# A change to a kernel

A Trainium2 kernel in raw Bass. Each change is traced through the code before it is run; then its result is given, and at the end why.

## The inputs

From the reference program:

~~~python
kernel_name = 'mk_xattn_ffn_d1_seqx_r4_336b1c'
~~~

The reference program's inputs, by name, type and shape:

~~~text
x: float32 [8, 256, 256]
ctx_1024: float32 [8, 256, 256]
L0_xattn_W_q: float32 [256, 256]
L0_xattn_W_k: float32 [256, 256]
L0_xattn_W_v: float32 [256, 256]
L0_xattn_b_v: float32 [256]
L0_xattn_W_o: float32 [256, 256]
L0_xattn_b_o: float32 [256]
L0_ffn_wg: float32 [256, 8]
L0_ffn_w1: float32 [8, 256, 1024]
L0_ffn_b1: float32 [8, 1024]
L0_ffn_w2: float32 [8, 1024, 256]
L0_ffn_b2: float32 [8, 256]
~~~

## The kernel

This version passes the check below. Parts that the changes do not touch are left out, as marked.

~~~python
from contextlib import ExitStack
import concourse.bass as bass
from concourse import mybir
P = 128
F32 = mybir.dt.float32
F32R = mybir.dt.float32r
BF16 = mybir.dt.bfloat16
I32 = mybir.dt.int32
U32 = mybir.dt.uint32
ALU = mybir.AluOpType
ACT = mybir.ActivationFunctionType
AX_X = mybir.AxisListType.X
HEADS = 16
HD = 16
HPG = 4
GROUPS = HEADS // HPG
VW = 32
# ... lines 18 to 23 stand in the diff
def wait_alone(eng, started, semaphore, value):
    if not isinstance(value, int):
        value = eng.to_reg(value)
    eng.wait_ge(started, 1)
    eng.wait_ge(semaphore, value)
def attention(nc, sem, sb, persist, x, ctx_in, Wq, Wk, Wv, bv, Wo, bo, wg, w1, b1, w2, b2, xn_rows, out):
    B, S, D = x.shape
    x_all, ident, dl_all, expert_all, ps = (persist[k] for k in ("x_all", "ident", "dl_all", "expert_all", "ps"))
    raw1, raw2, b1_sb, b2_bc = (persist[k] for k in ("raw1", "raw2", "b1_sb", "b2_bc"))
    tri, onesb, carry = (persist[k] for k in ("tri", "onesb", "carry"))
# ... lines 34 to 42 stand in the diff
    bv_bc = sb("bv_bc", [P, D], F32)
    bo_bc = sb("bo_bc", [P, D], F32)
    wg_sb = sb("wg_sb", [P, 2, EXPERTS], F32)
    identb = sb("identb", [P, P], BF16)
    mask0 = sb("mask0", [P, HPG, P], BF16)
    mask1 = sb("mask1", [P, 2, P], BF16)
    half = sb("half", [P, 2], F32)
    c_sb = sb("c_sb", [P, 2, D], F32)
# ... lines 51 to 62 stand in the diff
    cT_lo = sb("cT_lo", [P, 2, S], F32R)
    q_hi = sb("q_hi", [P, 2, S], F32R)
    q_lo = sb("q_lo", [P, 2, S], F32R)
    k_hi = sb("k_hi", [P, 2, S], F32R)
    k_lo = sb("k_lo", [P, 2, S], F32R)
    Qs = [sb(f"Qs{q}", [ROWS + 2, HEADS, S], F32R) for q in range(2)]
    Ks = [sb(f"Ks{q}", [ROWS + 2, HEADS, S], F32R) for q in range(2)]
    V = [sb(f"V{q}", [P, 2, HEADS, VW], F32) for q in range(2)]
    nm = sb("nm", [P, 2, HEADS], F32)
    nm_s = sb("nm_s", [P, 2, 2, HEADS], F32R)
    nmT = sb("nmT", [2 * HEADS, S], F32)
    PT = [sb(f"PT{g}", [P, HPG * (S + P)], F32) for g in range(2)]
    OT = sb("OT", [P, GROUPS, S], F32)
    rec = sb("rec", [P, 2, HEADS], F32)
    attn = sb("attn", [P, 2, HEADS, HD], F32)
    aT_hi = sb("aT_hi", [P, 2, S], F32R)
    aT_lo = sb("aT_lo", [P, 2, S], F32R)
    x2n = sb("x2n", [P, 2, D], F32)
    x2T = sb("x2T", [P, 2, S], F32)
    lg = sb("lg", [P, 2, EXPERTS], F32)
    top8 = sb("top8", [P, 2, 8], F32)
    idx8 = sb("idx8", [P, 2, 8], U32)
    x0_loaded, x_loaded = sem("x0_loaded"), sem("x_loaded")
    ctx_loaded = sem("ctx_loaded")
    wqkvo_loaded = [sem(f"w{n}_loaded") for n in "qkvo"]
    small_loaded = sem("small_loaded")
    const_tmp, const_ready, ones_ready = sem("const_tmp"), sem("const_ready"), sem("ones_ready")
    w_hi_ready, w_lo_ready = sem("w_hi_ready"), sem("w_lo_ready")
    ln1_stats, ln1_pow, xn_ready, xbo_ready = sem("ln1_stats"), sem("ln1_pow"), sem("xn_ready"), sem("xbo_ready")
    tx_done, tc_done = sem("tx_done"), sem("tc_done")
    xT_hi_ready, xT_lo_ready = sem("xT_hi_ready"), sem("xT_lo_ready")
    cT_hi_ready, cT_lo_ready = sem("cT_hi_ready"), sem("cT_lo_ready")
    q_done, k_done, v_done = sem("q_done"), sem("k_done"), sem("v_done")
    q_hi_ready, q_lo_ready = sem("q_hi_ready"), sem("q_lo_ready")
    k_hi_ready, k_lo_ready = sem("k_hi_ready"), sem("k_lo_ready")
    v_ready = sem("v_ready")
    q_stacked, k_stacked, max_stacked = sem("q_stacked"), sem("k_stacked"), sem("max_stacked")
    a_done, max_done, nm_ready, nmT_done, nmT_ready = (sem(n) for n in ("a_done", "max_done", "nm_ready", "nmT_done", "nmT_ready"))
    b_done, exp_done, mask_done, av_done, ot_ready = (sem(n) for n in ("b_done", "exp_done", "mask_done", "av_done", "ot_ready"))
    ott_done, rec_ready, norm_done = sem("ott_done"), sem("rec_ready"), sem("norm_done")
    at_done, aT_hi_ready, aT_lo_ready, op_done = sem("at_done"), sem("aT_hi_ready"), sem("aT_lo_ready"), sem("op_done")
    x2_ready, ln2_stats, ln2_pow, x2n_ready, x2n_stored = (sem(n) for n in ("x2_ready", "ln2_stats", "ln2_pow", "x2n_ready", "x2n_stored"))
    x2t_done, x2T_ready, rt_done, lg_ready, top_ready, top_used = (sem(n) for n in ("x2t_done", "x2T_ready", "rt_done", "lg_ready", "top_ready", "top_used"))
# ... lines 106 to 110 left out
    def steps(eng, step):
        step(-2, 0, max_part=False, score_part=False, out_part=False)
        step(-1, 1, score_part=False, out_part=False)
        step(0, 0, out_part=False)
        with eng.Fori(0, (B - 4) // 2) as it:
            step(2 * it + 1, 1)
            step(2 * it + 2, 0)
        step(B - 3, (B - 3) % 2)
# ... lines 119 to 124 stand in the diff
        if n >= 2:
            return [(dst[:, n].rearrange("p a b -> p (a b)"), w_raw[:, n].rearrange("p a b -> p (a b)"))]
        out = []
        for k in range(2):
            src = w_raw[:, n, k, :].rearrange("p (h f d) -> p f d h", f=2, d=HD)
            to = dst[:, n, k, :].rearrange("p (f d h) -> p f d h", f=2, d=HD)
            out += [(to[:, f], src[:, f]) for f in range(2)]
        return out
    block = nc.Block()
    with block:
        @block.sync
        def _(sp):
            sp.dma_start(x_all[:, 0:2, :], x_tiles[:, 0:2, :]).then_inc(x0_loaded, 16)
            sp.dma_start(c_sb[:, :, :], ctx_tiles[0]).then_inc(ctx_loaded, 16)
            sp.dma_start(w_raw[:, 0], Wq.rearrange("(k p) n -> p k n", p=P)).then_inc(wqkvo_loaded[0], 16)
# ... lines 140 to 146 left out
            def step(s, q, proj_part=True, max_part=True, score_part=True, out_part=True):
# ... lines 148 to 154 left out
                if proj_part:
                    if first(s, 0):
                        sp.wait_ge(ones_ready, 4)
                    else:
                        wait_alone(sp, started, b_done, GROUPS * (s + 1))
                    sp.wait_ge(q_hi_ready, s + 3)
                    stack(Qs[q], 0, q_hi, q_stacked)
                    stack(Qs[q], 2 * HD, q_hi, q_stacked)
                    sp.wait_ge(q_lo_ready, s + 3)
                    stack(Qs[q], HD, q_lo, q_stacked)
                if max_part:
                    wait_alone(sp, started, nmT_ready, s + 2)
                    sp.dma_start(Qs[1 - q][ROWS:ROWS + 2, :, :].bitcast(F32),
                                 nmT[:, :]).then_inc(max_stacked, 16)
                if proj_part:
                    wait_alone(sp, started, k_hi_ready, s + 3)
                    stack(Ks[q], 0, k_hi, k_stacked)
                    stack(Ks[q], HD, k_hi, k_stacked)
# ... lines 173 to 179 stand in the diff
            pool.dma_start(bv_bc[:, :], bv.rearrange("(a n) -> a n", a=1).broadcast_to([P, D])).then_inc(small_loaded, 16)
            pool.dma_start(bo_bc[:, :], bo.rearrange("(a n) -> a n", a=1).broadcast_to([P, D])).then_inc(small_loaded, 16)
            pool.dma_start(wg_sb[:, :, :], wg.rearrange("(k p) e -> p k e", p=P)).then_inc(small_loaded, 16)
            pool.memset(ident[:, :], 1.0).then_inc(const_tmp, 1)
            pool.wait_ge(const_tmp, 1)
            pool.affine_select(ident[:, :], ident[:, :], [[-1, P]], ALU.is_equal, 0.0, base=0, channel_multiplier=1).then_inc(const_ready, 1)
            def constants():
# ... lines 187 to 192 left out
                pool.memset(identb[:, :], 1.0).then_inc(const_tmp, 1)
                pool.memset(mask0[:, :, :], 0.0).then_inc(const_tmp, 1)
# ... lines 195 to 197 left out
                pool.affine_select(mask1[:, :, :], mask1[:, :, :], [[0, 2], [-1, P]], ALU.is_gt, MASKED, base=0, channel_multiplier=1).then_inc(const_ready, 1)
                pool.affine_select(mask0[:, :, :], mask0[:, :, :], [[0, HPG], [-1, P]], ALU.is_gt, MASKED, base=0, channel_multiplier=1).then_inc(const_tmp, 1)
                pool.wait_ge(const_tmp, 7)
                pool.memset(mask0[0:1, :, 0:1], 0.0).then_inc(const_ready, 1)
# ... lines 202 to 205 left out
                pool.iota(iota_e[:, :], [[1, EXPERTS]], base=0, channel_multiplier=0, **exact).then_inc(const_tmp, 1)
                pool.iota(iota_s[:, :], [[1, P]], base=0, channel_multiplier=0, **exact).then_inc(const_tmp, 1)
                pool.iota(iota_g[:, :], [[1, iota_g.shape[1]]], base=0, channel_multiplier=0, **exact).then_inc(const_tmp, 1)
                pool.iota(iota_k[:, :], [[1, iota_k.shape[1]]], base=1, channel_multiplier=0, **exact).then_inc(const_tmp, 1)
                pool.iota(iota_p[:, :], [[1, 1]], base=0, channel_multiplier=1, **exact).then_inc(const_tmp, 1)
                pool.wait_ge(const_tmp, 10)
                pool.affine_select(tri[:, :], tri[:, :], [[-1, P]], ALU.is_ge, 0.0, base=0, channel_multiplier=1).then_inc(const_tmp, 1)
# ... lines 213 to 221 stand in the diff
                pool.wait_ge(xn_ready, 2 * (n + 1))
                if first(n, 1):
                    pool.wait_ge(small_loaded, 48)
                xs = x_all[:, bass.ds(2 * n, 2), :]
                pool.tensor_tensor(xs, xs, bo_bc[:, :].unsqueeze(1).broadcast_to([P, 2, D]), ALU.add).then_inc(xbo_ready, 1)
            def step(s, q, proj_part=True, max_part=True, score_part=True, out_part=True):
                def mask(g):
                    wait_alone(pool, started, exp_done, GROUPS * s + g + 1)
                    p0 = PT[g % 2][:, 0:HPG * S].rearrange("p (h i) -> p h i", h=HPG)
                    p1 = PT[g % 2][:, HPG * S:].rearrange("p (h i) -> p h i", h=HPG)
                    pool.affine_select(p0[:, :, 0:1], p0[:, :, 0:1], [[0, HPG], [0, 1]], ALU.is_ge, 0.0, base=0, channel_multiplier=-1)
                    pool.affine_select(p0[:, :, 1:P], p0[:, :, 1:P], [[0, HPG], [1, P - 1]], ALU.is_gt, 0.0, base=1, channel_multiplier=-1).then_inc(mask_done, 1)
# ... lines 234 to 251 stand in the diff
            steps(pool, step)
            pool.wait_ge(const_tmp, 17)
        @block.scalar
        def _(act):
            def prefetch(n):
                e = n // 2
                if n % 2 == 0:
                    act.dma_start(raw1[e][:, :, :], w1[e].rearrange("(k p) h -> p k h", p=P)).then_inc(weights_loaded[e], 16)
                    act.dma_start(b1_sb[e][:, :], b1[e].rearrange("(p c) -> p c", p=P)).then_inc(biases_loaded[e], 16)
# ... lines 261 to 272 stand in the diff
                    if g >= 2:
                        act.wait_ge(av_done, GROUPS * s + g - 1)
                    elif not first(s, 1):
                        act.wait_ge(av_done, GROUPS * (s - 1) + g + 3)
                    act.activation(PT[g % 2][:, :], prob_score, ACT.Exp, scale=float(HD) ** -0.5).then_inc(exp_done, 1)
                def values(n):
                    act.wait_ge(av_done, GROUPS * s + 2 * n + 2)
# ... lines 280 to 354 stand in the diff
                    for (lo, src), (hi, _) in zip(weight_views(n, w_lo), weight_views(n, w_hi)):
# ... lines 356 to 425 stand in the diff
                    dve.wait_ge(nm_ready, 2 * (s + 1) + 1)
                    dve.tensor_tensor(nm_s[:, :, 1, :], nm[:, :, :], nm_s[:, :, 0, :].bitcast(F32), ALU.subtract).then_inc(nm_ready, 1)
                if proj_part and not (isinstance(s, int) and s + 3 >= B):
                    if first(s, -1):
                        dve.wait_ge(x_loaded, 16)
                    dve.wait_ge(xn_ready, 2 * (s + 3))
# ... lines 432 to 450 stand in the diff
                        dve.wait_ge(ones_ready, 4)
                        dve.wait_ge(small_loaded, 48)
# ... lines 453 to 459 stand in the diff
            dve.wait_ge(top_used, 3 * B)
# ... lines 461 to 489 stand in the diff
                    if not (first(s, 1) and g == 0):
                        pe.wait_ge(exp_done, GROUPS * s + g)
                    for hh in range(HPG):
                        h = HPG * g + hh
                        pe.matmul(prob_score[:, hh * S:(hh + 1) * S], Ks[q][:, h, 0:P], Qs[q][:, h, :], start=True, stop=True)
                    for hh in range(HPG):
                        h = HPG * g + hh
                        last = pe.matmul(prob_score[:, HPG * S + hh * P:HPG * S + (hh + 1) * P], Ks[q][:, h, P:S], Qs[q][:, h, P:S],
                                         start=True, stop=True)
                    last.then_inc(b_done, 1)
                def values(g):
                    pe.wait_ge(mask_done, 2 * (GROUPS * s + g + 1))
                    if g == 0:
                        pe.wait_ge(v_ready, s + 1)
                        if not first(s, 1):
                            pe.wait_ge(ot_ready, 2 * s)
                    if g == 2:
                        pe.wait_ge(ot_ready, 2 * s + 1)
                    for hh in range(HPG):
                        h = HPG * g + hh
                        out = value_bank[VW * hh:VW * hh + VW, (g % 2) * S:(g % 2) * S + S]
                        pe.matmul(out, V[q][:, 0, h, :], PT[g % 2][:, hh * S:(hh + 1) * S], start=True, stop=False)
                        last = pe.matmul(out[:, P:S], V[q][:, 1, h, :], PT[g % 2][:, HPG * S + hh * P:HPG * S + (hh + 1) * P],
                                         start=False, stop=True)
                    last.then_inc(av_done, 1)
                def turn_values(t):
                    if t == 0:
                        pe.wait_ge(ot_ready, 2 * s)
# ... lines 518 to 535 stand in the diff
                    if out_part:
                        pe.wait_ge(norm_done, 2 * s - 1)
                    elif first(s, -1):
# ... lines 539 to 671 stand in the diff
def experts(nc, sem, sb, persist, out, w1, b1, w2, b2, xn_rows):
    E, D, H = w1.shape
    T = xn_rows.shape[0]
    TILES = T // P
    KT = TOPK * TILES
    CAP = TOPK * T // E
    ST = CAP // P
    SLOTS = E * ST
    C = H // P
    ident, dl_all, expert_all, ps = (persist[k] for k in ("ident", "dl_all", "expert_all", "ps"))
# ... lines 682 to 701 left out
    part = sb("part", [P, 3, KT], BF16)
# ... lines 703 to 747 left out
    with block:
# ... lines 749 to 928 left out
        def _(pe):
# ... lines 930 to 934 left out
            for n in range(KT):
# ... lines 936 to 939 left out
                last = pe.matmul(ps[:, 1, 0:2 * SLOTS], in_slot[:, n, :], in_tile[:, n].rearrange("p a g -> p (a g)"),
# ... lines 941 to 994 left out
def program(nc, x, ctx_1024, Wq, Wk, Wv, bv, Wo, bo, wg, w1, b1, w2, b2, out):
    B, S, D = x.shape
    T = B * S
    C = w1.shape[2] // P
    KT = TOPK * T // P
    with ExitStack() as ctx:
        def sem(name):
            return ctx.enter_context(nc.semaphore(name))
        def sb(name, shape, dt):
            return ctx.enter_context(nc.sbuf_tensor(name, shape, dt))
        xn_rows = nc.dram_tensor("xn_rows", [T, D], F32, kind="Internal").ap()
        persist = {
            "x_all": sb("x_all", [P, T // P, D], F32),
            "ident": sb("ident", [P, P], F32),
            "dl_all": sb("dl_all", [P, T // P], F32),
            "expert_all": sb("expert_all", [P, TOPK, T // P], F32),
# ... lines 1011 to 1022 left out
            "ps": ctx.enter_context(nc.psum_tensor("ps", [P, 8, 512], F32)),
# ... lines 1024 to 1027 left out
        for part, args in ((attention, (x, ctx_1024, Wq, Wk, Wv, bv, Wo, bo, wg, w1, b1, w2, b2, xn_rows, out)),
                           (experts, (out, w1, b1, w2, b2, xn_rows))):
# ... lines 1030 to 1033 left out
def kernel(**inputs):
# ... lines 1035 to 1040 left out
    for name in _INS:
        a = _np.ascontiguousarray(inputs[name])
        arrays[f"in_{name}_dram"] = a
        args.append(nc.dram_tensor(f"in_{name}_dram", a.shape, _mybir.dt.from_np(a.dtype), kind="ExternalInput").ap())
# ... lines 1045 to 1048 left out
~~~

## The check

Each version is built for the chip and then run in the instruction-level simulator with its race detector on. The run must end, and the outputs must be finite and agree with the reference within bounds. A version can fail by a data race, a semaphore race, a deadlock, NaN or inf, wrong values, a read of memory that it has not written, or a refusal by the build. The simulator fills memory that was never written with NaN and refuses most reads of bytes that still belong to an earlier tile.

## Change 1, to the kernel above

~~~diff
--- before.py
+++ after.py
@@ -18,6 +18,7 @@
 ROWS = 3 * HD
 EPS = 1e-5
 MASKED = -1e38
+UNITS = 3 * GROUPS
 EXPERTS = 8
 TOPK = 2
 HALVES = 2
@@ -34,9 +35,10 @@
     iota_e, iota_s, iota_g, iota_k, iota_p = (persist[k] for k in ("iota_e", "iota_s", "iota_g", "iota_k", "iota_p"))
     started = persist["started"]
     weights_loaded, biases_loaded = persist["weights_loaded"], persist["biases_loaded"]
-    max_score = ps[:, 0:3, :].rearrange("p a b -> p (a b)")
+    max_bank = [ps[:, 0, :], ps[:, 1, :]]
     prob_score = ps[:, 3:6, :].rearrange("p a b -> p (a b)")
-    value_bank, bank = ps[:, 6, :], ps[:, 7, :]
+    value_bank = ps[:, 7, :]
+    bank = [ps[:, 2, :], ps[:, 6, :]]
     w_raw = sb("w_raw", [P, 4, 2, D], F32)
     w_hi = sb("w_hi", [P, 4, 2, D], F32R)
     w_lo = sb("w_lo", [P, 4, 2, D], F32R)
@@ -51,12 +53,12 @@
     xn = sb("xn", [P, 2, D], F32)
     st1 = sb("st1", [P, 2, 6], F32)
     mv1 = sb("mv1", [P, 2, 2], F32)
-    ve1 = sb("ve1", [P, 2], F32)
-    rs1 = sb("rs1", [P, 2], F32)
+    ve1 = sb("ve1", [P, 2, 2], F32)
+    rs1 = sb("rs1", [P, 2, 2], F32)
     st2 = sb("st2", [P, 2, 6], F32)
     mv2 = sb("mv2", [P, 2, 2], F32)
-    ve2 = sb("ve2", [P, 2], F32)
-    rs2 = sb("rs2", [P, 2], F32)
+    ve2 = sb("ve2", [P, 2, 2], F32)
+    rs2 = sb("rs2", [P, 2, 2], F32)
     xT_hi = sb("xT_hi", [P, 2, S], F32R)
     xT_lo = sb("xT_lo", [P, 2, S], F32R)
     cT_hi = sb("cT_hi", [P, 2, S], F32R)
@@ -119,6 +121,9 @@
         step(B - 2, (B - 2) % 2, proj_part=False)
         step(B - 1, (B - 1) % 2, proj_part=False, max_part=False)
         step(B, B % 2, proj_part=False, max_part=False, score_part=False)
+    def max_unit(u):
+        g, part = divmod(u, 3)
+        return (1, HPG * g + 2 * part, 2) if part < 2 else (0, HPG * g, HPG)
     def first(s, n):
         return isinstance(s, int) and s < n
     def weight_views(n, dst):
@@ -173,7 +178,7 @@
                     sp.wait_ge(k_lo_ready, s + 3)
                     stack(Ks[q], 2 * HD, k_lo, k_stacked)
             steps(sp, step)
-            sp.wait_ge(x2n_stored, 16 * B)
+            sp.wait_ge(x2n_stored, 16 * (B + 1))
             sp.wait_ge(x2_stored, 16 * B)
         @block.gpsimd
         def _(pool):
@@ -213,9 +218,12 @@
                 pool.memset(carry[:, :, 0:1], 0.0).then_inc(const_tmp, 1)
             def powers(n, stats, mv, ve, rs, done):
                 wait_alone(pool, started, stats, 4 * n + 4)
-                pool.tensor_scalar(ve[:, :], mv[:, :, 1], EPS, None, ALU.add).then_inc(done, 1)
-                pool.wait_ge(done, 2 * n + 1)
-                pool.tensor_tensor(rs[:, :], ve[:, :], half[:, :], ALU.pow).then_inc(done, 1)
+                pool.tensor_scalar(ve[:, 0, :], mv[:, :, 1], EPS, None, ALU.add).then_inc(done, 1)
+                pool.tensor_scalar(ve[:, 1, :], mv[:, :, 0], -1.0, None, ALU.mult).then_inc(done, 1)
+                wait_alone(pool, started, done, 4 * n + 2)
+                pool.tensor_tensor(rs[:, 0, :], ve[:, 0, :], half[:, :], ALU.pow).then_inc(done, 1)
+                wait_alone(pool, started, done, 4 * n + 3)
+                pool.tensor_tensor(rs[:, 1, :], ve[:, 1, :], rs[:, 0, :], ALU.mult).then_inc(done, 1)
             def norm_powers(n):
                 powers(n, ln1_stats, mv1, ve1, rs1, ln1_pow)
             def add_bias(n):
@@ -234,18 +242,17 @@
                     pool.affine_select(p1, p1, [[0, HPG], [1, P]], ALU.is_gt, 0.0, base=0, channel_multiplier=-1).then_inc(mask_done, 1)
                 if first(s, -1):
                     norm_powers(0)
-                if score_part:
-                    mask(0)
                 if proj_part:
                     add_bias(s + 2)
                 if first(s, -1):
                     constants()
                 if score_part:
+                    mask(0)
                     mask(1)
+                    mask(2)
                 if out_part:
                     powers(s - 1, ln2_stats, mv2, ve2, rs2, ln2_pow)
                 if score_part:
-                    mask(2)
                     mask(3)
                 if proj_part and not (isinstance(s, int) and s + 3 >= B):
                     norm_powers(s + 3)
@@ -261,12 +268,23 @@
                 else:
                     act.dma_start(raw2[e][:, :, :], w2[e].rearrange("(p c) m -> p c m", p=P)).then_inc(weights_loaded[e], 16)
                     act.dma_start(b2_bc[e][:, :], b2[e:e + 1, :].broadcast_to([P, D])).then_inc(biases_loaded[e], 16)
-            for n in range(4):
-                act.wait_ge(wqkvo_loaded[n], 16)
-                for dst, src in weight_views(n, w_hi):
-                    act.activation(dst, src, ACT.Copy).then_inc(w_hi_ready, 1)
-            def round_bank(dst, src=bank):
+            def round_weights():
+                for n in range(4):
+                    act.wait_ge(wqkvo_loaded[n], 16)
+                    for dst, src in weight_views(n, w_hi):
+                        act.activation(dst, src, ACT.Copy).then_inc(w_hi_ready, 1)
+            def round_bank(dst, src):
                 return act.activation(dst[:, :, :].rearrange("p a b -> p (a b)"), src, ACT.Copy)
+            def normalise(dst, n, mean_scale, done):
+                for t in range(2):
+                    x_tile = x_all[:, bass.ds(2 * n + t, 1), :].rearrange("p a m -> p (a m)")
+                    act.activation(dst[:, t, :], x_tile, ACT.Identity, bias=mean_scale[:, 1, t:t + 1],
+                                   scale=mean_scale[:, 0, t:t + 1]).then_inc(done, 1)
+            def norm_x(n):
+                wait_alone(act, started, ln1_pow, 4 * (n + 1))
+                if not first(n, 1):
+                    wait_alone(act, started, tx_done, n)
+                normalise(xn, n, rs1, xn_ready)
             def step(s, q, proj_part=True, max_part=True, score_part=True, out_part=True):
                 def exp(g):
                     act.wait_ge(b_done, GROUPS * s + g + 1)
@@ -280,75 +298,68 @@
                     if not first(s, 1):
                         act.wait_ge(ott_done, 2 * s)
                     act.activation(OT[:, 2 * n:2 * n + 2, :].rearrange("p a b -> p (a b)"), value_bank, ACT.Copy).then_inc(ot_ready, 1)
-                if score_part:
-                    exp(0)
                 if proj_part:
                     act.wait_ge(tx_done, s + 3)
                     if not first(s, -1):
                         act.wait_ge(q_done, s + 2)
-                    round_bank(xT_hi).then_inc(xT_hi_ready, 1)
-                if score_part:
-                    exp(1)
+                    round_bank(xT_hi, bank[0]).then_inc(xT_hi_ready, 1)
+                if score_part:
+                    exp(0)
                 if proj_part:
                     act.wait_ge(tc_done, s + 3)
                     if not first(s, -1):
                         act.wait_ge(v_done, s + 2)
-                    round_bank(cT_hi).then_inc(cT_hi_ready, 1)
-                if proj_part:
+                    round_bank(cT_hi, bank[1]).then_inc(cT_hi_ready, 1)
                     act.wait_ge(q_done, s + 3)
                     if not first(s, -1):
                         act.wait_ge(q_stacked, 48 * (s + 2))
-                    round_bank(q_hi).then_inc(q_hi_ready, 1)
+                    round_bank(q_hi, bank[0]).then_inc(q_hi_ready, 1)
+                if score_part:
+                    exp(1)
+                if proj_part:
+                    act.wait_ge(k_done, s + 3)
+                    if not first(s, -1):
+                        act.wait_ge(k_stacked, 48 * (s + 2))
+                    round_bank(k_hi, bank[1]).then_inc(k_hi_ready, 1)
                 if out_part:
                     act.wait_ge(at_done, s)
-                    if not first(s, 2):
-                        act.wait_ge(op_done, s - 1)
-                    round_bank(aT_hi).then_inc(aT_hi_ready, 1)
+                    round_bank(aT_hi, bank[0]).then_inc(aT_hi_ready, 1)
                 if score_part:
                     exp(2)
                 if isinstance(s, int) and s in prefetch_steps:
                     prefetch(prefetch_steps.index(s))
                 if score_part:
                     values(0)
-                if proj_part:
-                    act.wait_ge(k_done, s + 3)
-                    if not first(s, -1):
-                        act.wait_ge(k_stacked, 48 * (s + 2))
-                    round_bank(k_hi).then_inc(k_hi_ready, 1)
-                if score_part:
                     exp(3)
                 if out_part:
+                    act.wait_ge(ln2_pow, 4 * s)
+                    act.wait_ge(x2n_stored, 16 * s)
+                    normalise(x2n, s - 1, rs2, x2n_ready)
                     act.wait_ge(x2t_done, s)
-                    if not first(s, 2):
-                        act.wait_ge(rt_done, s - 1)
-                    round_bank(x2T).then_inc(x2T_ready, 1)
+                    round_bank(x2T, bank[0]).then_inc(x2T_ready, 1)
+                if score_part:
+                    values(1)
                 if max_part:
                     act.wait_ge(nmT_done, s + 2)
                     if not first(s, 0):
                         act.wait_ge(max_stacked, 16 * (s + 1))
-                    act.activation(nmT[:, :], bank[0:2 * HEADS, 0:S], ACT.Copy).then_inc(nmT_ready, 1)
-                if score_part:
-                    values(1)
+                    act.activation(nmT[:, :], bank[1][0:2 * HEADS, 0:S], ACT.Copy).then_inc(nmT_ready, 1)
+                if proj_part and not (isinstance(s, int) and s + 3 >= B):
+                    norm_x(s + 3)
             prefetch_steps = [-1, 0, B - 3, B - 2]
+            round_weights()
+            norm_x(0)
             steps(act, step)
         @block.vector
         def _(dve):
             dve.memset(half[:, :], -0.5).then_inc(started, 1)
+            dve.memset(x2n[:, :, :], 0.0).then_inc(x2n_stored, 16)
             def norm_stats(tiles, st, mv, stats, n):
                 for t in range(2):
                     dve.bn_stats(st[:, t, :], tiles[:, t, :]).then_inc(stats, 1)
                 wait_alone(dve, started, stats, 4 * n + 2)
                 for t in range(2):
                     dve.bn_aggr(mv[:, t, :], st[:, t, :]).then_inc(stats, 1)
-            def norm_apply(out, tiles, mv, rs, done):
-                for t in range(2):
-                    dve.tensor_scalar(out[:, t, :], tiles[:, t, :], mv[:, t, 0:1], rs[:, t:t + 1],
-                                      ALU.subtract, ALU.mult).then_inc(done, 1)
-            def norm_x(n):
-                dve.wait_ge(ln1_pow, 2 * (n + 1))
-                if not first(n, 1):
-                    dve.wait_ge(tx_done, n)
-                norm_apply(xn, x_all[:, bass.ds(2 * n, 2), :], mv1, rs1, xn_ready)
             def split_weights():
                 n_hi = 0
                 for n in range(4):
@@ -356,70 +367,72 @@
                         n_hi += 1
                         dve.wait_ge(w_hi_ready, n_hi)
                         dve.tensor_tensor(lo, src, hi.bitcast(F32), ALU.subtract).then_inc(w_lo_ready, 1)
-            def split_lo(lo, hi, hi_ready, n, done):
+            def split_lo(lo, hi, src, hi_ready, n, done):
                 dve.wait_ge(hi_ready, n)
-                dve.tensor_tensor(lo[:, :, :].rearrange("p a b -> p (a b)"), bank,
+                dve.tensor_tensor(lo[:, :, :].rearrange("p a b -> p (a b)"), src,
                                   hi[:, :, :].rearrange("p a b -> p (a b)").bitcast(F32), ALU.subtract).then_inc(done, 1)
+            def top_two(n):
+                wait_alone(dve, started, lg_ready, n + 1)
+                for t in range(2):
+                    dve.max(top8[:, t, :], lg[:, t, :]).then_inc(top_ready, 1)
+                wait_alone(dve, started, top_ready, 4 * n + 2)
+                for t in range(2):
+                    dve.max_index(idx8[:, t, :], top8[:, t, :], lg[:, t, :]).then_inc(top_ready, 1)
+                dve.tensor_tensor(dl_all[:, bass.ds(2 * n, 2)], top8[:, :, 1], top8[:, :, 0], ALU.subtract).then_inc(top_used, 1)
+                dve.wait_ge(top_ready, 4 * n + 4)
+                for k in range(TOPK):
+                    dve.tensor_copy(expert_all[:, k, bass.ds(2 * n, 2)], idx8[:, :, k]).then_inc(top_used, 1)
             def step(s, q, proj_part=True, max_part=True, score_part=True, out_part=True):
-                def maxima(g):
-                    dve.wait_ge(a_done, GROUPS * (s + 1) + g + 1)
-                    if g == 0 and not first(s, 0):
-                        dve.wait_ge(nm_ready, 2 * (s + 1))
-                    h = slice(HPG * g, HPG * g + HPG)
-                    dve.tensor_reduce(nm[:, 1, h], max_score[:, 0:HPG * S].rearrange("p (h j) -> p h j", h=HPG),
-                                      AX_X, ALU.max, negate=True)
-                    dve.tensor_reduce(nm[:, 0, h], max_score[:, HPG * S:].rearrange("p (h j) -> p h j", h=HPG),
-                                      AX_X, ALU.max, negate=True).then_inc(max_done, 1)
+                def maxima(pair):
+                    for u in (2 * pair, 2 * pair + 1):
+                        dve.wait_ge(a_done, UNITS * (s + 1) + u + 1)
+                        if u == 0 and not first(s, 0):
+                            dve.wait_ge(nm_ready, 2 * (s + 1))
+                        tile, h, count = max_unit(u)
+                        dve.tensor_reduce(nm[:, tile, h:h + count], max_bank[u % 2].rearrange("p (h j) -> p h j", h=count),
+                                          AX_X, ALU.max, negate=True).then_inc(max_done, 1)
                 def normalise(t):
                     dve.wait_ge(ott_done, 2 * (s - 1) + t + 1)
-                    heads = bank.rearrange("p (h c) -> p h c", c=VW)
+                    heads = bank[t].rearrange("p (h c) -> p h c", c=VW)
                     dve.reciprocal(rec[:, t, :], heads[:, :, HD]).then_inc(rec_ready, 1)
                     dve.wait_ge(rec_ready, 2 * (s - 1) + t + 1)
-                    if not first(s, 2):
-                        dve.wait_ge(at_done, s - 1)
                     dve.tensor_tensor(attn[:, t], heads[:, :, 0:HD], rec[:, t, :].unsqueeze(2).broadcast_to([P, HEADS, HD]),
                                       ALU.mult).then_inc(norm_done, 1)
                 if first(s, -1):
                     dve.wait_ge(x0_loaded, 16)
                     norm_stats(x_all[:, 0:2, :], st1, mv1, ln1_stats, 0)
-                    norm_x(0)
                     split_weights()
                 if out_part:
                     normalise(0)
+                    normalise(1)
                 if max_part:
                     maxima(0)
                 if proj_part:
-                    split_lo(xT_lo, xT_hi, xT_hi_ready, s + 3, xT_lo_ready)
-                if out_part:
-                    normalise(1)
-                if proj_part:
-                    split_lo(cT_lo, cT_hi, cT_hi_ready, s + 3, cT_lo_ready)
+                    split_lo(xT_lo, xT_hi, bank[0], xT_hi_ready, s + 3, xT_lo_ready)
+                    split_lo(cT_lo, cT_hi, bank[1], cT_hi_ready, s + 3, cT_lo_ready)
                 if max_part:
                     maxima(1)
                 if proj_part:
-                    split_lo(q_lo, q_hi, q_hi_ready, s + 3, q_lo_ready)
-                if out_part:
-                    split_lo(aT_lo, aT_hi, aT_hi_ready, s, aT_lo_ready)
+                    split_lo(q_lo, q_hi, bank[0], q_hi_ready, s + 3, q_lo_ready)
                 if max_part:
                     maxima(2)
+                if proj_part:
+                    split_lo(k_lo, k_hi, bank[1], k_hi_ready, s + 3, k_lo_ready)
+                if out_part:
+                    split_lo(aT_lo, aT_hi, bank[0], aT_hi_ready, s, aT_lo_ready)
+                if max_part:
+                    maxima(3)
                 if out_part:
                     x2 = x_all[:, bass.ds(2 * (s - 1), 2), :]
                     dve.wait_ge(op_done, s)
                     dve.wait_ge(xbo_ready, s)
-                    dve.tensor_tensor(x2, bank.rearrange("p (t m) -> p t m", t=2), x2, ALU.add).then_inc(x2_ready, 1)
+                    dve.tensor_tensor(x2, bank[1].rearrange("p (t m) -> p t m", t=2), x2, ALU.add).then_inc(x2_ready, 1)
                     wait_alone(dve, started, x2_ready, s)
                     norm_stats(x2, st2, mv2, ln2_stats, s - 1)
-                if proj_part:
-                    split_lo(k_lo, k_hi, k_hi_ready, s + 3, k_lo_ready)
-                if out_part:
-                    dve.wait_ge(ln2_pow, 2 * s)
-                    if not first(s, 2):
-                        dve.wait_ge(x2n_stored, 16 * (s - 1))
-                        dve.wait_ge(x2t_done, s - 1)
-                    norm_apply(x2n, x2, mv2, rs2, x2n_ready)
-                if max_part:
-                    maxima(3)
-                    dve.wait_ge(max_done, GROUPS * (s + 2))
+                if max_part:
+                    maxima(4)
+                    maxima(5)
+                    dve.wait_ge(max_done, UNITS * (s + 2))
                     if not first(s, 0):
                         dve.wait_ge(nmT_done, s + 1)
                     dve.tensor_copy(nm_s[:, :, 0, :], nm[:, :, :]).then_inc(nm_ready, 1)
@@ -432,19 +445,8 @@
                     norm_stats(x_all[:, bass.ds(2 * (s + 3), 2), :], st1, mv1, ln1_stats, s + 3)
                 if out_part:
                     dve.wait_ge(rt_done, s)
-                    dve.tensor_copy(lg[:, :, :], bank[:, 0:2 * EXPERTS].rearrange("p (t e) -> p t e", t=2)).then_inc(lg_ready, 1)
-                    wait_alone(dve, started, lg_ready, s)
-                    for t in range(2):
-                        dve.max(top8[:, t, :], lg[:, t, :]).then_inc(top_ready, 1)
-                    wait_alone(dve, started, top_ready, 4 * (s - 1) + 2)
-                    for t in range(2):
-                        dve.max_index(idx8[:, t, :], top8[:, t, :], lg[:, t, :]).then_inc(top_ready, 1)
-                    dve.tensor_tensor(dl_all[:, bass.ds(2 * (s - 1), 2)], top8[:, :, 1], top8[:, :, 0], ALU.subtract).then_inc(top_used, 1)
-                    dve.wait_ge(top_ready, 4 * (s - 1) + 4)
-                    for k in range(TOPK):
-                        dve.tensor_copy(expert_all[:, k, bass.ds(2 * (s - 1), 2)], idx8[:, :, k]).then_inc(top_used, 1)
-                if proj_part and not (isinstance(s, int) and s + 3 >= B):
-                    norm_x(s + 3)
+                    dve.tensor_copy(lg[:, :, :], bank[1][:, 0:2 * EXPERTS].rearrange("p (t e) -> p t e", t=2)).then_inc(lg_ready, 1)
+                    top_two(s - 1)
                 if proj_part:
                     dve.wait_ge(v_done, s + 3)
                     if first(s, -1):
@@ -453,7 +455,7 @@
                     elif not first(s, 0):
                         dve.wait_ge(av_done, GROUPS * (s + 1))
                     dve.tensor_tensor(V[q][:, :, :, 0:HD],
-                                      bank.rearrange("p (t h d) -> p t h d", t=2, h=HEADS),
+                                      bank[0].rearrange("p (t h d) -> p t h d", t=2, h=HEADS),
                                       bv_bc[:, :].rearrange("p (h d) -> p h d", h=HEADS).unsqueeze(1).broadcast_to([P, 2, HEADS, HD]),
                                       ALU.add).then_inc(v_ready, 1)
             steps(dve, step)
@@ -461,29 +463,24 @@
         @block.tensor
         def _(pe):
             def step(s, q, proj_part=True, max_part=True, score_part=True, out_part=True):
-                def a_scores(g):
+                def a_scores(pair):
                     Q, K = Qs[1 - q], Ks[1 - q]
-                    if g == 0:
-                        pe.wait_ge(q_stacked, 48 * (s + 2))
-                        pe.wait_ge(k_stacked, 48 * (s + 2))
-                        if first(s, 0):
-                            pe.wait_ge(const_ready, 4)
-                    if not (first(s, 0) and g == 0):
-                        pe.wait_ge(max_done, GROUPS * (s + 1) + g)
-                    for pair in range(2):
-                        for o in range(2):
-                            hh = 2 * pair + o
-                            h = HPG * g + hh
-                            pe.matmul(max_score[:, hh * S:(hh + 1) * S], Q[0:ROWS, h, P:S], K[0:ROWS, h, :],
-                                      start=(o == 0), stop=False, skip_group_check=True)
-                        diag = max_score[:, 2 * pair * S:(2 * pair + 2) * S].rearrange("p (h j) -> p h j", h=2)[:, :, P:S]
-                        pe.matmul(diag, identb[:, :], mask1[:, :, :], start=False, stop=True, skip_group_check=True)
-                    for hh in range(HPG):
-                        h = HPG * g + hh
-                        pe.matmul(max_score[:, HPG * S + hh * P:HPG * S + (hh + 1) * P], Q[0:ROWS, h, 0:P], K[0:ROWS, h, 0:P],
-                                  start=(hh == 0), stop=False, skip_group_check=True)
-                    pe.matmul(max_score[:, HPG * S:], identb[:, :], mask0[:, :, :].rearrange("p h j -> p (h j)"),
-                              start=False, stop=True, skip_group_check=True).then_inc(a_done, 1)
+                    for u in (2 * pair, 2 * pair + 1):
+                        if u == 0:
+                            pe.wait_ge(q_stacked, 48 * (s + 2))
+                            pe.wait_ge(k_stacked, 48 * (s + 2))
+                            if first(s, 0):
+                                pe.wait_ge(const_ready, 4)
+                        if not (first(s, 0) and u < 2):
+                            pe.wait_ge(max_done, UNITS * (s + 1) + u - 1)
+                        tile, h0, count = max_unit(u)
+                        width = (tile + 1) * P
+                        for h in range(count):
+                            pe.matmul(max_bank[u % 2][:, h * width:(h + 1) * width], Q[0:ROWS, h0 + h, tile * P:(tile + 1) * P],
+                                      K[0:ROWS, h0 + h, 0:width], start=(h == 0), stop=False, skip_group_check=True)
+                        diag = max_bank[u % 2].rearrange("p (h j) -> p h j", h=count)[:, :, tile * P:]
+                        pe.matmul(diag, identb[:, :], mask1[:, :, :] if tile else mask0[:, :, :],
+                                  start=False, stop=True, skip_group_check=True).then_inc(a_done, 1)
                 def b_scores(g):
                     if g == 0:
                         pe.wait_ge(max_stacked, 16 * (s + 1))
@@ -518,18 +515,19 @@
                         if not (isinstance(s, int) and s > B - 2):
                             pe.wait_ge(v_ready, s + 2)
                         else:
+                            pe.wait_ge(x2T_ready, s - 1)
+                    else:
+                        if not (isinstance(s, int) and s > B - 1):
+                            pe.wait_ge(nmT_ready, s + 1)
+                        else:
                             pe.wait_ge(lg_ready, s - 1)
-                    elif proj_part:
-                        pe.wait_ge(xT_lo_ready, s + 3)
-                    else:
-                        pe.wait_ge(norm_done, 2 * s - 1)
                     for g in range(GROUPS):
-                        last = pe.transpose(bank[:, g * P:(g + 1) * P], OT[:, g, t * P:(t + 1) * P], ident[:, :])
+                        last = pe.transpose(bank[t][:, g * P:(g + 1) * P], OT[:, g, t * P:(t + 1) * P], ident[:, :])
                     last.then_inc(ott_done, 1)
-                def turn(tile, done):
+                def turn(to, tile, done):
                     for k in range(2):
                         for t in range(2):
-                            last = pe.transpose(bank[:, k * S + t * P:k * S + (t + 1) * P], tile(t)[:, k * P:(k + 1) * P], ident[:, :])
+                            last = pe.transpose(to[:, k * S + t * P:k * S + (t + 1) * P], tile(t)[:, k * P:(k + 1) * P], ident[:, :])
                     last.then_inc(done, 1)
                 def turn_x():
                     pe.wait_ge(xn_ready, 2 * (s + 3))
@@ -539,133 +537,130 @@
                         pe.wait_ge(const_ready, 1)
                     else:
                         pe.wait_ge(v_ready, s + 2)
-                    turn(lambda t: xn[:, t, :], tx_done)
+                    turn(bank[0], lambda t: xn[:, t, :], tx_done)
                 def turn_context():
                     pe.wait_ge(ctx_loaded, 16 * (s + 3))
                     if out_part:
                         pe.wait_ge(norm_done, 2 * s)
-                    else:
-                        pe.wait_ge(xT_lo_ready, s + 3)
-                    turn(lambda t: c_sb[:, t, :], tc_done)
+                    elif first(s, 0) and not first(s, -1):
+                        pe.wait_ge(k_lo_ready, s + 2)
+                    elif first(s, 1) and not first(s, 0):
+                        pe.wait_ge(nmT_ready, s + 1)
+                    turn(bank[1], lambda t: c_sb[:, t, :], tc_done)
                 def turn_attention():
                     pe.wait_ge(norm_done, 2 * s)
                     if proj_part:
                         pe.wait_ge(q_lo_ready, s + 3)
-                    turn(lambda t: attn[:, t].rearrange("p h d -> p (h d)"), at_done)
+                    turn(bank[0], lambda t: attn[:, t].rearrange("p h d -> p (h d)"), at_done)
                 def turn_x2():
                     pe.wait_ge(x2n_ready, 2 * s)
-                    if proj_part:
-                        pe.wait_ge(k_lo_ready, s + 3)
-                    turn(lambda t: x2n[:, t, :], x2t_done)
+                    turn(bank[0], lambda t: x2n[:, t, :], x2t_done)
                 def turn_maxima():
                     pe.wait_ge(nm_ready, 2 * (s + 2))
                     if out_part:
-                        pe.wait_ge(x2T_ready, s)
+                        pe.wait_ge(lg_ready, s)
                     else:
                         pe.wait_ge(k_lo_ready, s + 3)
                     for t in range(2):
-                        last = pe.transpose(bank[0:2 * HEADS, t * P:(t + 1) * P],
+                        last = pe.transpose(bank[1][0:2 * HEADS, t * P:(t + 1) * P],
                                             nm_s[:, t].rearrange("p a h -> p (a h)").bitcast(F32), ident[:, :])
                     last.then_inc(nmT_done, 1)
-                def project_turned(n, hi, lo, done):
+                def project_turned(to, n, hi, lo, done):
                     for f in range(2):
                         m = 0
                         for k in range(2):
                             for w, a in ((w_hi, hi), (w_lo, hi), (w_hi, lo)):
                                 m += 1
-                                last = pe.matmul(bank[:, f * S:(f + 1) * S], w[:, n, k, f * P:(f + 1) * P], a[:, k, :],
+                                last = pe.matmul(to[:, f * S:(f + 1) * S], w[:, n, k, f * P:(f + 1) * P], a[:, k, :],
                                                  start=(m == 1), stop=(m == 6))
                     last.then_inc(done, 1)
-                def project(n, hi, lo, done):
+                def project(to, n, hi, lo, done):
                     for t in range(2):
                         m = 0
                         for k in range(2):
                             for a, w in ((hi, w_hi), (lo, w_hi), (hi, w_lo)):
                                 m += 1
-                                last = pe.matmul(bank[:, t * D:(t + 1) * D], a[:, k, t * P:(t + 1) * P], w[:, n, k, :],
+                                last = pe.matmul(to[:, t * D:(t + 1) * D], a[:, k, t * P:(t + 1) * P], w[:, n, k, :],
                                                  start=(m == 1), stop=(m == 6))
                     last.then_inc(done, 1)
                 def queries():
                     pe.wait_ge(xT_lo_ready, s + 3)
                     if first(s, -1):
                         pe.wait_ge(w_lo_ready, 10)
-                    pe.wait_ge(cT_lo_ready, s + 3)
-                    project_turned(0, xT_hi, xT_lo, q_done)
+                    project_turned(bank[0], 0, xT_hi, xT_lo, q_done)
                 def keys():
                     pe.wait_ge(cT_lo_ready, s + 3)
+                    project_turned(bank[1], 1, cT_hi, cT_lo, k_done)
+                def project_values():
                     if out_part:
-                        pe.wait_ge(x2_ready, s)
+                        pe.wait_ge(x2T_ready, s)
                     else:
                         pe.wait_ge(q_lo_ready, s + 3)
-                    project_turned(1, cT_hi, cT_lo, k_done)
-                def project_values():
-                    if out_part:
-                        pe.wait_ge(lg_ready, s)
-                    elif max_part:
-                        pe.wait_ge(nmT_ready, s + 2)
-                    else:
-                        pe.wait_ge(k_lo_ready, s + 3)
-                    project(2, cT_hi, cT_lo, v_done)
+                    project(bank[0], 2, cT_hi, cT_lo, v_done)
                 def outputs():
                     pe.wait_ge(aT_lo_ready, s)
-                    project(3, aT_hi, aT_lo, op_done)
+                    if proj_part:
+                        pe.wait_ge(k_lo_ready, s + 3)
+                    project(bank[1], 3, aT_hi, aT_lo, op_done)
                 def router():
                     pe.wait_ge(x2T_ready, s)
                     if first(s, 2):
                         pe.wait_ge(small_loaded, 48)
-                    if max_part:
-                        pe.wait_ge(nmT_ready, s + 2)
                     for t in range(2):
                         for k in range(2):
-                            last = pe.matmul(bank[:, t * EXPERTS:(t + 1) * EXPERTS], x2T[:, k, t * P:(t + 1) * P],
+                            last = pe.matmul(bank[1][:, t * EXPERTS:(t + 1) * EXPERTS], x2T[:, k, t * P:(t + 1) * P],
                                              wg_sb[:, k, :], start=(k == 0), stop=(k == 1))
                     last.then_inc(rt_done, 1)
+                if max_part:
+                    a_scores(0)
+                if out_part:
+                    turn_values(0)
+                if out_part:
+                    turn_values(1)
+                if proj_part:
+                    turn_x()
                 if score_part:
                     b_scores(0)
-                if out_part:
-                    turn_values(0)
-                if max_part:
-                    a_scores(0)
-                if proj_part:
-                    turn_x()
+                if proj_part:
+                    turn_context()
+                if max_part:
+                    a_scores(1)
+                if proj_part:
+                    queries()
                 if score_part:
                     b_scores(1)
-                if out_part:
-                    turn_values(1)
+                if max_part:
+                    a_scores(2)
+                if proj_part:
+                    keys()
                 if score_part:
                     values(0)
-                if proj_part:
-                    turn_context()
-                if max_part:
-                    a_scores(1)
-                if proj_part:
-                    queries()
+                if out_part:
+                    turn_attention()
                 if score_part:
                     b_scores(2)
-                if out_part:
-                    turn_attention()
-                if max_part:
-                    a_scores(2)
+                if max_part:
+                    a_scores(3)
+                if score_part:
+                    values(1)
                 if out_part:
                     outputs()
-                if score_part:
-                    values(1)
-                if proj_part:
-                    keys()
-                if max_part:
-                    a_scores(3)
+                if max_part:
+                    a_scores(4)
                 if score_part:
                     b_scores(3)
+                if score_part:
+                    values(2)
+                if max_part:
+                    a_scores(5)
                 if out_part:
                     turn_x2()
                 if score_part:
-                    values(2)
+                    values(3)
+                if out_part:
+                    router()
                 if max_part:
                     turn_maxima()
-                if out_part:
-                    router()
-                if score_part:
-                    values(3)
                 if proj_part:
                     project_values()
             steps(pe, step)
~~~

### Trace

1. Hunks in order.
- `UNITS` = 12.
- PSUM: `max_bank` = banks 0,1; `prob_score` stays 3-5; `bank` = banks 2,6; `value_bank` = 7.
- `ve*`/`rs*` become [P,2,2].
- `max_unit` added. SP's final `x2n_stored` wait is 16*(B+1).
- Pool `powers`: four increments; the masks move.
- ACT: gains `normalise` and `norm_x`, is reordered, and loses the op_done and rt_done waits.
- DVE: `x2n` memset with +16, 12 maxima units, `norm_apply` gone, `top_two`, reorder; waits on at_done, ln2_pow, x2n_stored and x2t_done removed.
- PE: A units, per-bank waits, new order.

2. Maxima units. u=0: (1,0,2); u=1: (1,2,2); u=2: (0,0,4); u=11: (0,12,4). Two widths of 256 or four of 128 both fill 512 fp32, one bank. The diagonal is [P,2,128] against `mask1` or [P,4,128] against `mask0`; shapes agree. `start=(h == 0)` clears the bank once, later heads write disjoint columns, and the mask accumulates on set bits. All 16 heads are covered for both tiles.

3. Can PE overwrite a max bank under the DVE read? Unit u waits `UNITS * (s + 1) + u - 1`. At s=-1, u=2 needs 1 (unit 0 reduced); u=11 needs 10. At s=0, u=0 needs 11, exactly old units 0..10, so bank 0 is free; u=1 needs 12. The DVE waits for a_done 12(s+1)+u+1. Both counts fit, and twelve being even keeps `u % 2` consistent across steps.

4. Bank 2 on PE, full step: turn_values(0), turn_x, queries, turn_attention, turn_x2, project_values.
- turn_values(0): `v_ready, s + 2` is the previous step's values; at s=B-1 and B, x2T_ready s-1 closes the last turn_x2.
- turn_x: norm_done 2s-1, from normalise(0). At s=-1 and 0 it is v_ready s+2.
- queries: xT_lo_ready. turn_attention: norm_done 2s, plus q_lo_ready s+3 when the projection ran.
- turn_x2: aT_lo_ready was already waited for in `outputs`.
- project_values: x2T_ready s, or q_lo_ready s+3 without output.
Each `lo` waits for its `hi`, so both readers are finished.

5. Bank 6: turn_values(1), turn_context, keys, outputs, router, turn_maxima.
- turn_values(1): `nmT_ready, s + 1`; at s=B, where step B-1 had no maxima, lg_ready B-1.
- turn_context: s=-2 is first use; s=-1 waits k_lo_ready 1; s=0 waits nmT_ready 1; later norm_done 2s.
- keys: cT_lo_ready. outputs: k_lo_ready s+3.
- router shows no x2_ready wait. Does it overwrite the projection early? turn_x2 precedes it and waits x2n_ready 2s, reached through x2_ready, ln2_stats, ln2_pow and ACT. Closed.
- turn_maxima: lg_ready s, or k_lo_ready s+3 at s=-1,0.

6. Pool powers. Increment 1 writes `ve[:,0]`, 2 writes `ve[:,1]`, a wait for 4n+2, 3 writes `rs[:,0]`, a wait for 4n+3, 4 writes `rs[:,1]`. Consumers use 4(n+1) and 4*s with n=s-1. ACT computes rs*x + (-mean*rs), the same normalisation; the Trainium skill's ScalarE page allows [128,1] pointer scale and bias. Pool touches SBUF only.

7. Buffers whose waits were removed.
- `mv2`: DVE rewrites it at step s; Pool read it at s-1. In s-1 the DVE waited rt_done, behind x2n_ready and ln2_pow. Ordered.
- `rs1`: Pool rewrites only after ln1_stats, which the DVE issues after xn_ready 2(s+3). `rs2`: the same chain through rt_done.
- `attn`: the DVE's aT_lo of s-1 waited aT_hi_ready, hence at_done s-1.
- `aT_hi`: ACT waited x2t_done s-1, which PE issues after outputs; matmuls complete in program order.
- `x2T`: ACT waits at_done s first; turn_attention follows the old router on PE.
- `x2n` against the PE read: ACT itself waited x2t_done s-1.
- `xn`: `tx_done, n`. add_bias still waits xn_ready before changing x.

8. `x2n_stored`. The memset gives 16; at s=1 ACT needs 16, which only the memset can supply, since the first store needs x2n written. At s=2 it needs 32, the memset plus store 0. The final 16*(B+1) matches B stores, as the old 16*B did. The store lines are left out. The DMA page says to dedicate a semaphore that is 0 at first DMA use, and the skill's main page gives compute increments as 1; this one is 16 already, from a DVE instruction. By arithmetic no wait is ambiguous, but acceptance by the build cannot be read here, so a residual risk stays.

9. Deadlock, full step. PE: A0, TV0, TV1, TX, B0, TC, A1, Q, B1, A2, K, V0, TA, B2, A3, V1, O, A4, B3, V2, A5, TX2, V3, R, TM, PV.
- A0 needs old maxima and stacks of step s-1. DVE normalises, then M0; A1 needs M0. Q needs xT_lo after M0.
- cT_hi follows exp(0), whose B0 precedes TC. B1 needs exp(0). A2 needs M1, which follows cT_lo only.
- V0 needs mask(0); add_bias before it needs last step's xn. E2 needs B2 and V0.
- A3 needs M2, not M3. O needs aT_lo and k_lo, both before M3. A4's last unit needs M3.
- E3 needs B3 and V1. V2 needs mask(2) and ot_ready 2s+1, from ACT after V1.
- A5 needs M4, after x2, which needs O. TX2 needs powers after mask(2), not mask(3). V3 needs mask(3), after powers. OT copy 1 follows x2T on ACT and needs V3, after TX2.
- lg needs R; TM needs lg and M5; nmT needs TM; norm_x(s+3) needs norm_powers after mask(3). No cycle.

10. Edges. s=-2: DVE stats, Pool powers(0), ACT round_weights then norm_x(0) (ln1_pow 4), Pool add_bias(0), then constants. split_weights needs only w_hi. queries needs w_lo 10 = 4+4+1+1. norm_x(1) needs ln1_pow 8 and tx_done 1. s=B: only output parts; at_done, ln2_pow 4B and x2n_stored 16B (B-1 stores plus memset) are all reachable.

11. `OT`: ACT waits ott_done 2s, after both turns. Space grows by 32 bytes per partition, small.

12. No fault was found in the printed lines. The riskiest access is the router's write to bank 6 without its own x2 wait, closed by `pe.wait_ge(x2n_ready, 2 * s)`. The remaining doubt is the DVE +16 on a DMA semaphore. The forecast is a pass.

Verdict before the run: it passes the check (chance of passing: 77 in 100).

### Result

The version passed the check.

## Why change 1 passed

A near version failed with a data race:

~~~text
PsumBankConflict: PSUM bank conflict (core 0): Activation READ(ps) and the earlier PE WRITE(ps) both use PSUM bank 6, partitions 0-31, and nothing orders them: the earlier instruction is PE instruction #474 and engine Activation is only synchronized with PE instructions through #470.
Prior Instruction I-2419 :  PE Matmult out=[dt.float32@ps_set+3336:[[4096, 128], [1, 8]]] in=[dt.float32@wg_sb_set+8:[[16, 128], [1, 8]], dt.float32@x2T_set+384:[[512, 128], [1, 128]]] start_tensor_calc=False stop_tensor_calc=True tile_size=(128, 128) tile_position=(0, 0)  update:S[rt_done]++1
[cut]
~~~

From that version to this one (the hunks that bear on the fault; 6 others are left out):

~~~diff
--- before.py
+++ after.py
@@ -560,5 +559,5 @@
                     pe.wait_ge(nm_ready, 2 * (s + 2))
                     if out_part:
-                        pe.wait_ge(x2_ready, s)
+                        pe.wait_ge(lg_ready, s)
                     else:
                         pe.wait_ge(k_lo_ready, s + 3)
@@ -610,5 +609,5 @@
                     for t in range(2):
                         for k in range(2):
-                            last = pe.matmul(bank[1][:, LG + t * EXPERTS:LG + (t + 1) * EXPERTS], x2T[:, k, t * P:(t + 1) * P],
+                            last = pe.matmul(bank[1][:, t * EXPERTS:(t + 1) * EXPERTS], x2T[:, k, t * P:(t + 1) * P],
                                              wg_sb[:, k, :], start=(k == 0), stop=(k == 1))
                     last.then_inc(rt_done, 1)
@@ -659,10 +658,10 @@
                 if score_part:
                     values(3)
+                if out_part:
+                    router()
+                if max_part:
+                    turn_maxima()
                 if proj_part:
                     project_values()
-                if max_part:
-                    turn_maxima()
-                if out_part:
-                    router()
             steps(pe, step)
 def experts(nc, sem, sb, persist, out, w1, b1, w2, b2, xn_rows):
~~~

The place most easily broken is bank 6 at the end of a step, where router logits and transposed maxima share it. PE now issues `router()` before `turn_maxima()`. The latter waits `pe.wait_ge(lg_ready, s)`, so the DVE has copied the logits before PE writes the bank again. ACT reads `bank[1][0:2 * HEADS, 0:S]` only after `act.wait_ge(nmT_done, s + 2)`. That increment comes from a PE instruction after the router, and matmuls complete in program order. The next write, `turn_values(1)`, waits `nmT_ready, s + 1`.

In the near version `turn_maxima()` came first, waiting on `x2_ready`, and the router followed without a wait for `nmT_ready`. It wrote columns from `LG` = 256. The message names the PE write with `S[rt_done]++1` at element 3336 = 6*512 + 256 + 8, the second tile's logits. The ACT read on partitions 0-31 of bank 6 is likely the `nmT` copy: ACT was synchronized through #470, the write was #474. Separate columns did not help. The deciding rule, stated by the Trainium skill's PSUM page and by the message, is ordering by bank and 32-partition quadrant. The kernel before change 1 used the old order too, but its router held `pe.wait_ge(nmT_ready, s + 2)`.

The trace in hindsight. Step 5 decided it, recording the bank 6 order and "turn_maxima: lg_ready s". It did not follow ACT's `nmT` read against the router's write, which is the pair the near version broke; step 12 instead named the router's write after the projection, closed by `x2n_ready`. Step 8 rested on left-out store lines. The result settles its doubt only for the build and simulator: a DVE +16 on `x2n_stored` was accepted there. What the chip does with it was not run.

To carry over. When a wait between two users of one PSUM bank is dropped or their order swapped, check each other engine's read against the neighbouring PE writes of that bank and quadrant, even where the columns are disjoint.
